# A change to a kernel

A Trainium2 kernel in raw Bass. Each change is traced through the code before it is run; then its result is given, and at the end why.

## The inputs

The reference program's inputs, by name, type and shape:

~~~text
x: float32 [12500, 32]
src: int32 [400000]
dst: int32 [400000]
edge_attr_32: float32 [400000, 32]
L0_gnn_w1_W: float32 [32, 32]
L0_gnn_w1_b: float32 [32]
L0_gnn_w2_W: float32 [32, 32]
L0_gnn_w2_b: float32 [32]
L0_gnn_a: float32 [1, 32]
L2_gnn_W1: float32 [96, 64]
L2_gnn_b1: float32 [64]
L2_gnn_W2: float32 [64, 32]
L2_gnn_b2: float32 [32]
~~~

## The kernel

This version passes the check below. Parts that the changes do not touch are left out, as marked.

~~~python
import concourse.bass as bass
from concourse import mybir
from contextlib import ExitStack
P = 128
N_NODES, N_EDGES, FEAT, HID = 12500, 400000, 32, 64
NH = -(-N_NODES // P)
N_PAD = NH * P
TILES = N_EDGES // P
SUB = 32
BLOCK = 512
N_BLOCKS = -(-(TILES + N_NODES - 1) // BLOCK)
SLOTS = N_BLOCKS * BLOCK
SLOT_COLS = SLOTS // P
PAIR = 2 * SUB
CHUNK = 512
LANES = CHUNK // P
GROUPS = 4
CHUNKS = -(-N_EDGES // CHUNK)
GROUP_CHUNKS = -(-CHUNKS // GROUPS)
GROUP_EDGES = GROUP_CHUNKS * CHUNK
E_PAD = GROUPS * GROUP_EDGES
ATTEND_STEPS, COUNT_SUBS = 4, 10
COUNTED_PAIRS = GROUP_CHUNKS // ATTEND_STEPS * COUNT_SUBS // 2
QUARTER = N_EDGES // GROUPS
STAGES = 3
GROUP = P
# ... lines 27 to 32 stand in the diff
SRC_PIECES = 11
SLOT_BATCH = 31
N_BATCHES = SLOT_COLS // SLOT_BATCH
# ... lines 36 to 41 stand in the diff
f32, bf16, i32, u8 = mybir.dt.float32, mybir.dt.bfloat16, mybir.dt.int32, mybir.dt.uint8
f16, u16 = mybir.dt.float16, mybir.dt.uint16
ALU = mybir.AluOpType
ACT = mybir.ActivationFunctionType
AX = mybir.AxisListType
class Names:
    pass
def rows_of(ap):
    return bass.IndirectOffsetOnAxis(ap=ap, axis=0)
def over_features(ap):
    return ap.unsqueeze(2).to_broadcast([P, ap.shape[1], FEAT])
def prepare_constants(nc, sb, sem, pb, D, S):
# ... lines 54 to 65 left out
    zeroed = sem("const_fills_made")
# ... lines 67 to 76 left out
    with nc.Block() as block:
# ... lines 78 to 104 left out
        def _(act):
            act.wait_ge(zeroed, 1)
            act.dma_start(D.slot_flags[:].rearrange("(p i) o -> p (i o)", p=P),
                          zeros[:, 0:(SLOTS + P) // P].bitcast(i32)).then_inc(flags_zero, 16)
            for s in range(COUNTED_PAIRS, SLOTS // PAIR):
                act.dma_start(D.matrix[s], zeros[:].bitcast(u8)[:, 0:NH * PAIR]).then_inc(rest_zero, 16)
            act.wait_ge(rest_zero, 16 * (SLOTS // PAIR - COUNTED_PAIRS))
        @block.gpsimd
        def _(pool):
# ... lines 114 to 132 left out
            pg.affine_select(out=S.group_pick[:], in_=S.group_pick[:], compare_op=ALU.not_equal, fill=1.0,
                             base=0, pattern=[[-FEAT, GROUPS]], channel_multiplier=1).then_inc(made, 1)
            pool.wait_ge(heads_loaded, 32)
            full = tile_head_cols - 1
            last = TILES - 1 - full * P
# ... lines 138 to 141 left out
            for r in range(tile_head_cols):
                n = P if r < full else last
                pg.indirect_dma_start(out=D.slot_flags[:], out_offset=rows_of(theta[0:n, r:r + 1]),
                                      in_=ones_i[0:n, :], in_offset=None).then_inc(flags_set, 16)
            pool.wait_ge(flags_set, 16 * tile_head_cols)
        @block.vector
        def _(dve):
# ... lines 149 to 155 stand in the diff
            dve.wait_ge(keep_made, 1)
            nc.vector.tensor_scalar(neg[:], keep[:], 1.0, -NEG, ALU.subtract, ALU.mult).then_inc(neg_made, 1)
            dve.wait_ge(made, 2)
            nc.vector.tensor_copy(S.ident_bf[:], S.ident[:])
def prepare_slots_and_nodes(nc, sb, sem, pb, D, S):
    C, B = SLOT_COLS, SLOT_BATCH
# ... lines 162 to 165 left out
    full = N_NODES // P
# ... lines 167 to 177 left out
    whole = sb("whole", [C, P], f32)
# ... lines 179 to 185 left out
    count = sb("count", [P, C], f32)
# ... lines 187 to 209 left out
    multiplied = sem("nodes_multiplied")
# ... lines 211 to 216 left out
    gathered = [sem(f"slots_edges{u}_gathered") for u in range(2)]
# ... lines 218 to 226 left out
    steps = [0]
    def link(ins):
        steps[0] += 1
        ins.then_inc(v, 1)
        nc.vector.wait_ge(v, steps[0])
        return steps[0]
# ... lines 233 to 442 left out
    end, begin = S.stat[:, 1], S.mean_scale[:]
# ... lines 444 to 448 left out
    steps = [0]
    def link(ins):
        steps[0] += 1
        ins.then_inc(v, 1)
        nc.vector.wait_ge(v, steps[0])
        return steps[0]
# ... lines 455 to 482 left out
        def _(act):
            act.wait_ge(v, S.root_at)
            nc.scalar.activation(end, tmp[:], ACT.Sqrt).then_inc(rooted, 1)
# ... lines 486 to 488 left out
    ring = sb("ring", [P, 2, GROUPS, LANES], i32)
# ... lines 490 to 504 left out
    stage = sb("stage", [P, STAGES, NH, PAIR], u8)
# ... lines 506 to 510 left out
    first_listed = sem("attend_first_sources_listed")
    listed = [sem(f"attend_sources{u}_listed") for u in range(2)]
    gathered = [sem(f"attend_rows{u}_gathered") for u in range(2)]
# ... lines 514 to 527 left out
    counted = [sem(f"matrix_sub{u}_quarters_counted") for u in range(2)]
# ... lines 529 to 531 left out
    V = 3
# ... lines 533 to 593 left out
            def one(i, t, is_last):
                for m in SHARE[t]:
                    count(i, m)
                turn_back(i, t)
                if not is_last:
                    turn(*after(i, t))
# ... lines 600 to 644 left out
            def one(i, t, is_last):
                for m in SHARE[t][:-1]:
                    compare(i, m)
                scan_scores(i, t)
                compare(i, SHARE[t][-1])
                scan_sums(i, t)
# ... lines 651 to 738 left out
    T, square, mean, spread = T[:, cols], S.square[:, cols], S.stat[:, 0, cols], S.stat[:, 1, cols]
# ... lines 740 to 748 left out
def take_root(nc, act, S, cols, nth):
    act.wait_ge(S.root_go, nth)
    nc.scalar.activation(S.stat[:, 1, cols], S.stat[:, 1, cols], ACT.Sqrt).then_inc(S.root_done, 1)
def finish_attention(nc, sb, sem, pb, D, S):
    S.square = sb("square_finish_attention", [P, NH, FEAT], f32)
    last = sb("last", [P, NH, Y0_ROW], f32)
    cut = sb("cut", [P, GROUPS - 1, Y0_ROW], f32)
    cut_dst = sb("cut_dst", [P, GROUPS - 1, 2], i32)
# ... lines 757 to 759 left out
    side = sb("side", [P, GROUPS, NH], f32)
    other = sb("other", [P, NH], f32)
    total = sb("total", [P, NH], f32)
    part = sb("part", [P, NH, FEAT], f32)
    cuts = sem("finish0_cuts_loaded")
    gathered = S.slice_gathered
    v = sem("finish0_vector_step")
    weighed = sem("finish0_weighed")
    steps, sided = [0], []
    def link(ins):
        steps[0] += 1
        ins.then_inc(v, 1)
        nc.vector.wait_ge(v, steps[0])
        return steps[0]
    with nc.Block() as block:
        @block.sync
        def _(sp):
            for g in range(GROUPS - 1):
                e = (g + 1) * GROUP_EDGES - 1
                sp.dma_start(cut[:, g, :], D.scan0[e:e + 1, :].to_broadcast([P, Y0_ROW])).then_inc(cuts, 16)
                sp.dma_start(cut_dst[:, g, :], D.dst[e:e + 2].unsqueeze(0).to_broadcast([P, 2])).then_inc(cuts, 16)
        @block.gpsimd
        def _(pool):
            for h in range(NH):
                nc.gpsimd.indirect_dma_start(out=last[:, h, :], out_offset=None, in_=D.scan0[:, :],
                                             in_offset=rows_of(S.last_edge[:, h:h + 1])).then_inc(gathered[h // SLICE], 16)
# ... lines 786 to 822 left out
        def _(act):
            for n, cols in enumerate(STRETCHES):
                act.wait_ge(v, sided[n])
                nc.scalar.activation(side[:, :, cols], side[:, :, cols], ACT.Exp).then_inc(weighed, 1)
                take_root(nc, act, S, cols, n + 1)
def propagate(nc, sb, sem, pb, D, S, name, turn, before, after):
# ... lines 829 to 854 stand in the diff
        eng.wait_ge(loaded[u], uses * 16 + 16)
    def counts_as_bits(nth, side):
        return part[:, nth, side].rearrange("p h t (s w) -> p s h t w", s=GROUP_PAIRS)
    def widen_on_act(k, b, u):
        side = SIDES[0]
        raw_ready(nc.scalar, k, b, u, 0)
        for s in range(GROUP_PAIRS):
            last = nc.scalar.copy(counts_as_bits(u % 2, side)[:, s],
                                  raw[:, u, s, side.start * PAIR:side.stop * PAIR].rearrange("p (h w t) -> p h t w", t=2, w=PAIR // 2))
        last.then_inc(widened[0][u], 1)
    def widen_on_dve(k, b, u):
        side = SIDES[1]
        raw_ready(nc.vector, k, b, u, 1)
        pairs_of = raw[:, u].bitcast(u16)[:, :, side.start * (PAIR // 2):side.stop * (PAIR // 2)].rearrange("p s (h w) -> p s h w", w=PAIR // 2)
# ... lines 869 to 887 stand in the diff
            with sp.Fori(first, first + ROUNDS) as k:
                with sp.Fori(0, N_BLOCKS) as b:
                    for u in range(LANES):
                        uses = sp.snap(sp.to_reg(k * N_BLOCKS + b))
                        sp.wait_ge(S.tables_done, 1)
                        for q in range(len(SIDES)):
                            sp.wait_ge(widened[q][u], uses)
# ... lines 895 to 897 left out
        def _(act):
            def keep_sums(k, b, u):
                n, blocks, _ = place_of(k, b, u)
                if u == 0:
                    act.wait_ge(stored, blocks * 16)
                act.wait_ge(spread, n + 1)
                nc.scalar.copy(whole[:, u], p_whole[:, u, 0:FEAT]).then_inc(kept, 1)
                if u == LANES - 1:
# ... lines 906 to 928 stand in the diff
                n, uses, _ = place_of(k, b, u)
# ... lines 930 to 969 stand in the diff
                column = slice(group, group + 1) if isinstance(group, int) else bass.ds(group, 1)
                numbers = slice(group * P, group * P + P) if isinstance(group, int) else bass.ds(group * P, P)
                nc.vector.tensor_scalar(mask[:, u % 2], rows[:, numbers], S.node_col[:, column], 1.0 / COUNT_UNIT, ALU.is_equal, ALU.mult)
                dve.wait_ge(multiplied[len(SIDES) - 1][u % 2], pairs + 1)
                nc.vector.tensor_reduce(added[:, u % 2], p_dense[:, u, 0:3 * FEAT].rearrange("p (c f) -> p f c", c=3),
                                        AX.X, ALU.add).then_inc(summed_parts, 1)
                dve.wait_ge(summed_parts, n + 1)
# ... lines 977 to 1067 stand in the diff
    STEPS = -(-QUARTER // CHUNK)
    TURNS = STEPS // RING
    last_rows = QUARTER - (STEPS - 1) * CHUNK
    ring = sb("ring2", [P, RING, ROWS], i32)
# ... lines 1072 to 1082 left out
    out = sb("out2", [P, 2, ROWS, FEAT], f32)
    w1 = sb("w1_2", [P, PARTS, HALVES, P], f32)
    w2 = sb("w2_2", [P, HALVES, P], f32)
# ... lines 1086 to 1093 stand in the diff
    flagged = [sem(f"judge_flags{b}_loaded") for b in range(2)]
    src_turned, edges_turned, spaced, held = (sem(f"judge_{what}") for what in (
# ... lines 1096 to 1098 left out
    stored = [sem(f"judge_maxima{u}_stored") for u in range(2)]
# ... lines 1100 to 1115 left out
    def before(it, u, many):
        return (it, u - many) if u >= many else (it - 1, u - many + RING)
    def is_last(it, u):
# ... lines 1119 to 1121 left out
    def await_count(eng, signal, count):
        if not (isinstance(count, int) and count <= 0):
            eng.wait_ge(signal, count)
    def awaited(eng, count):
        return count if isinstance(count, int) else eng.snap(eng.to_reg(count))
    def by_lane(turned):
        return turned.rearrange("p (r l) -> p l r", l=ROWS)
    with nc.Block() as block:
        @block.gpsimd
# ... lines 1131 to 1146 stand in the diff
                for part in range(PARTS):
                    sp.dma_start(w1[rows, part, :, rows],
                                 D.W1[part * FEAT:(part + 1) * FEAT, :].rearrange("f (h j) -> f h j", h=HALVES)).then_inc(w_loaded, 16)
# ... lines 1150 to 1152 left out
            def load(it, u):
                first = it * RING * CHUNK + u * CHUNK
# ... lines 1155 to 1166 left out
            def load_flags(it, b):
# ... lines 1168 to 1171 left out
                first = it * RING * CHUNK + 2 * b * CHUNK
                for flags, kept in ((keep, D.keep), (neg, D.neg)):
                    of_each = kept[stretch(first, (GROUPS - 1) * QUARTER + 2 * CHUNK)]
                    of_each = bass.AP(of_each.tensor, of_each.offset, [[QUARTER, GROUPS], [0, FEAT], [1, 2 * CHUNK]])
                    sp.dma_start(flags[:, 2 * b:2 * b + 2].rearrange("p s c -> p (s c)"), of_each).then_inc(flagged[b], 16)
            def one(it, u):
# ... lines 1178 to 1183 stand in the diff
            def lift(it, u):
                here = it * RING + u
# ... lines 1186 to 1189 left out
                for half in range(HALVES):
                    for part, feat in ((2, attr_feat), (1, dst_feat), (0, src_feat)):
                        last = nc.tensor.matmul(p_hid[:, u % 2, half], w1[:, part, half], feat[:, u % 2],
# ... lines 1193 to 1202 left out
            def one(it, u):
                lift(it, u)
                if not (isinstance(it, int) and it + u == 0):
                    send(*before(it, u, 1))
# ... lines 1207 to 1241 left out
            def one(it, u):
                front(it, u)
                if not (isinstance(it, int) and it * RING + u < 2):
                    top(*before(it, u, 2))
# ... lines 1246 to 1249 left out
        def _(act):
            def list_sources(it, u):
                nc.scalar.copy(ring[:, u], S.src_all[:, stretch(it * (RING * ROWS) + u * ROWS, ROWS)]).then_inc(listed, 1)
            def rectify(it, u):
# ... lines 1254 to 1256 left out
                for half in range(HALVES):
                    last = nc.scalar.activation(hidden[:, u % 2, half], p_hid[:, u % 2, half], ACT.Relu, bias=b1[:, half:half + 1])
                last.then_inc(rectified, 1)
            def store(it, u):
                first = it * RING * CHUNK + u * CHUNK
# ... lines 1262 to 1265 left out
                else:
                    for q in range(GROUPS):
                        act.dma_start(along_quarters(D.scan2, first, used)[q],
                                      of_quarters(out[q * FEAT:q * FEAT + used, u % 2])).then_inc(stored[u % 2], 16)
            def one(it, u):
                if not isinstance(it, int) or it < TURNS - 1:
                    act.wait_ge(gathered[u], it * (16 * ROWS) + 16 * ROWS)
                    list_sources(it + 1, u)
# ... lines 1274 to 1281 stand in the diff
                store(TURNS - 1, u)
            for u in range(2):
                act.wait_ge(stored[u], 16 * (STEPS // 2 + (GROUPS - 1) * u))
def finish_judging(nc, sb, sem, pb, D, S):
    S.square = sb("square_finish_judging", [P, NH, FEAT], f32)
# ... lines 1287 to 1289 left out
    part = sb("part", [P, NH, FEAT], f32)
    CUTS = GROUPS - 1
    more = sb("more", [P, NH, FEAT], f32)
    cut = sb("cut2", [P, CUTS, FEAT], f32)
    cut_dst = sb("cut_dst2", [P, CUTS, 2], i32)
    cut_dst_f = sb("cut_dst2_f", [P, CUTS, 2], f32)
    both = sb("both", [P, 2, NH], f32)
    cut_loaded = sem("finish2_cut_loaded")
# ... lines 1298 to 1304 stand in the diff
        ins.then_inc(v, 1)
        nc.vector.wait_ge(v, steps[0])
        return steps[0]
    with nc.Block() as block:
        @block.sync
        def _(sp):
            sp.dma_start(b2[:], D.b2[:].unsqueeze(0).to_broadcast([P, FEAT])).then_inc(b2_loaded, 16)
            for c in range(CUTS):
                e = (c + 1) * QUARTER - 1
                sp.dma_start(cut[:, c], D.scan2[e:e + 1, :].to_broadcast([P, FEAT])).then_inc(cut_loaded, 16)
                sp.dma_start(cut_dst[:, c], D.dst[e:e + 2].unsqueeze(0).to_broadcast([P, 2])).then_inc(cut_loaded, 16)
        @block.gpsimd
        def _(pool):
            for h in range(NH):
                nc.gpsimd.indirect_dma_start(out=best[:, h, :], out_offset=None, in_=D.scan2[:, :],
                                             in_offset=rows_of(S.last_edge[:, h:h + 1])).then_inc(gathered[h // SLICE], 16)
        @block.vector
        def _(dve):
# ... lines 1323 to 1335 left out
            for n, cols in enumerate(SLICES):
# ... lines 1337 to 1343 left out
                normalize(nc.vector, link, S.work, S, S.x, cols, root + n + 1)
        @block.scalar
# ... lines 1346 to 1360 stand in the diff
    D.w1_W, D.w1_b, D.w2_W, D.w2_b, D.a = w1_W, w1_b, w2_W, w2_b, a
    D.W1, D.b1, D.W2, D.b2 = W1, b1, W2, b2
    def dram(name, shape, dt):
        return nc.dram_tensor(name, shape, dt, kind="Internal").ap()
    D.slot_flags = dram("slot_flags", [SLOTS + P, 1], i32)
    D.edge_table = dram("edge_table", [TILES, 2 * P], i32)
    D.keep = dram("keep_flags", [E_PAD], bf16)
    D.neg = dram("neg_flags", [E_PAD], bf16)
    D.inject = dram("inject", [E_PAD + N_PAD, FEAT], f32)
    D.table0 = dram("table0", [N_PAD, 2 * FEAT], f32)
    D.table2 = dram("table2", [N_PAD, FEAT], f32)
    D.matrix = dram("matrix", [SLOTS // PAIR, P, NH * PAIR], u8)
    D.node_rows = dram("node_rows", [SLOT_COLS, P], u8)
    D.goes_on = dram("groups_go_on", [SLOT_COLS, 1], f32)
    D.scan0 = dram("scan0", [E_PAD, Y0_ROW], f32)
    D.scan2 = dram("scan2", [N_EDGES, FEAT], f32)
    D.slot_sums = dram("slot_sums", [SLOTS, FEAT], f32)
    with ExitStack() as whole:
        def keeper(stack, alloc, prefix=""):
            return lambda name, *spec: stack.enter_context(alloc(prefix + name, *spec))
        sb = keeper(whole, nc.sbuf_tensor)
        sem = keeper(whole, nc.semaphore)
        S = Names()
        S.tables_done = sem("tables_done")
        S.root_go, S.root_done = sem("variance_made"), sem("root_taken")
        S.slice_gathered = [sem(f"ends_of_slice{n}_gathered") for n in range(len(SLICES))]
        S.rows_loaded = sem("propagate_rows_loaded")
        S.raw_loaded, S.group_carried = (
            [sem(f"propagate_{what}{u}") for u in range(RAW_BUFFERS)] for what in ("raw_loaded", "group_carried"))
        S.part_widened, S.part_multiplied = (
# ... lines 1391 to 1399 stand in the diff
        S.before = sb("before", [P, P], f32)
        S.group_pick = sb("group_pick", [P, GROUPS], f32)
        S.ramp_hi = sb("ramp_hi", [P, NH], bf16)
        S.ramp_lo = sb("ramp_lo", [P, P], bf16)
# ... lines 1404 to 1410 stand in the diff
            sb(name, [P, NH], i32) for name in ("last_slot", "last_edge", "first_edge"))
        def stage(build, *more):
            if only and build.__name__ not in only:
                return
            with ExitStack() as local:
                prefix = "_".join([build.__name__, *more[:1], ""])
                build(nc, keeper(local, nc.sbuf_tensor, prefix), sem, keeper(local, nc.psum_tensor, prefix), D, S, *more)
        stages = [lambda: stage(prepare_constants)]
        def matrix():
            with ExitStack() as local:
# ... lines 1421 to 1423 left out
                stage(prepare_ends)
                stage(attend_and_count)
# ... lines 1426 to 1436 stand in the diff
    import numpy as _np
# ... lines 1438 to 1450 left out
~~~

## The check

Each version is built for the chip and then run in the instruction-level simulator with its race detector on. The run must end, and the outputs must be finite and agree with the reference within bounds. A version can fail by a data race, a semaphore race, a deadlock, NaN or inf, wrong values, a read of memory that it has not written, or a refusal by the build. The simulator fills memory that was never written with NaN and refuses most reads of bytes that still belong to an earlier tile.

## Change 1, to the kernel above

~~~diff
--- before.py
+++ after.py
@@ -27,6 +27,7 @@
 N_GROUPS = SLOTS // GROUP
 GROUP_PAIRS = GROUP // PAIR
 SPLIT_AT = 24
+WINDOW = BLOCK // P
 COUNT_UNIT = 2.0 ** -24
 SIDES = (slice(0, SPLIT_AT), slice(SPLIT_AT, NH))
 RAW_BUFFERS = LANES
@@ -36,6 +37,8 @@
 SLICE = 14
 SLICES = [slice(first, first + SLICE) for first in range(0, NH, SLICE)]
 STRETCHES = [slice(0, 3 * SLICE), slice(3 * SLICE, 6 * SLICE), slice(6 * SLICE, NH)]
+READY = [min(N_BLOCKS, -(-(TILES + P * (h + 1)) // BLOCK)) for h in range(NH)]
+WINDOWS = len(set(READY))
 NEG = -1.0e30
 EPS = 1e-5
 Y0_ROW = FEAT + 2
@@ -149,7 +152,7 @@
             nc.vector.memset(zeros[:], 0.0)
             nc.vector.memset(zero_bf[:], 0.0).then_inc(zeroed, 1)
             nc.vector.memset(dst_sb[:, 0:1], -1).then_inc(zeroed, 1)
-            nc.vector.memset(S.src_all[:], 0).then_inc(zeroed, 1)
+            nc.vector.memset(S.src_all, 0).then_inc(zeroed, 1)
             dve.wait_ge(dst_loaded, 32)
             nc.vector.tensor_tensor(keep[:], dst_sb[:, 1:dst_run + 1], dst_sb[:, 0:dst_run],
                                     ALU.is_equal).then_inc(keep_made, 1)
@@ -829,26 +832,49 @@
     ROUNDS = 3
     raw = sb("raw", [P, RAW_BUFFERS, GROUP_PAIRS, NH * PAIR], u8)
     part = sb("part", [P, 2, NH, 2, GROUP // 2], u16)
-    split = sb("split", [P, NH, 3, FEAT], bf16)
+    own_split = sb("split", [P, NH, 3, FEAT], bf16)
     rows = sb("rows", [P, SLOT_COLS * P], u8)
     goes_on = sb("goes_on", [1, SLOT_COLS], f32)
     mask = sb("mask", [P, 2, GROUP], f32)
     added = sb("added", [P, 2, FEAT], f32)
     whole = sb("whole", [P, LANES, FEAT], f32)
-    sums = scaled = S.square = S.base
     p_dense = pb("p_dense", [P, RAW_BUFFERS, 512], f32)
     p_whole = pb("p_whole", [P, RAW_BUFFERS, 512], f32)
+    split_words = NH * 3 * FEAT // 2
+    spare_split = S.spare[:, 0:split_words].bitcast(bf16).rearrange("p (h c f) -> p h c f", c=3, f=FEAT)
+    square = S.spare[:, split_words:split_words + WINDOW * FEAT].rearrange("p (h f) -> p h f", f=FEAT)
     loaded, rows_loaded, widened = S.raw_loaded, S.rows_loaded, S.part_widened
     multiplied, carried = S.part_multiplied, S.group_carried
-    splitted, summed_parts, spread, kept, stored, *gathered = S.group_sems
+    splitted, summed_parts, spread, kept, stored, gathered, normalized, put = S.group_sems
     first = turn * ROUNDS
     v = sem(name + "_vector_step")
-    root = len(STRETCHES) + 1 + turn * (len(SLICES) + 1)
-    steps = [0]
+    begin, end = READY[0], N_BLOCKS
+    columns = {j: slice(READY.index(j), READY.index(j) + READY.count(j)) for j in range(begin, end + 1)}
+    offset = columns[begin + 1].start - (begin + 1) * WINDOW
+    assert all(columns[j] == slice(j * WINDOW + offset, j * WINDOW + offset + WINDOW) for j in range(begin + 1, end))
+    early = columns[end - 1].start
+    many = WINDOWS
+    first_split = turn * (len(SIDES) + (ROUNDS - 1) * many)
+    first_root = len(STRETCHES) + turn * (many + len(SLICES))
+    def split_of(k):
+        return spare_split if (k - first) % 2 else own_split
     def place_of(k, b, u):
         return k * N_GROUPS + b * LANES + u, k * N_BLOCKS + b, k * (N_GROUPS // 2) + b * 2 + u // 2
     def next_of(b, u):
         return (b, u + 1) if u + 1 < LANES else (b + 1, 0)
+    def prior_of(b, u):
+        return (b, u - 1) if u else (b - 1, LANES - 1)
+    def columns_of(j):
+        return columns[j] if isinstance(j, int) else bass.ds(j * WINDOW + offset, WINDOW)
+    def width_of(j):
+        return columns[j].stop - columns[j].start if isinstance(j, int) else WINDOW
+    def gathers_until(k, j):
+        ended = columns[j].stop if isinstance(j, int) else j * WINDOW + (offset + WINDOW)
+        return ended * 16 + k * (16 * NH)
+    def root_of(j):
+        return j + (first_root + 1 - begin)
+    def normalized_until(j):
+        return j + (turn * many + 1 - begin)
     def raw_ready(eng, k, b, u, q):
         _, uses, pairs = place_of(k, b, u)
         eng.wait_ge(multiplied[q][u % 2], pairs)
@@ -869,19 +895,6 @@
         bits = counts_as_bits(u % 2, side)
         nc.vector.tensor_scalar(bits[:, :, :, 0], pairs_of, 255, None, ALU.bitwise_and)
         nc.vector.tensor_scalar(bits[:, :, :, 1], pairs_of, 8, None, ALU.logical_shift_right).then_inc(widened[1][u], 1)
-    def over_groups(eng, k, one, is_last=False):
-        for u in range(LANES):
-            one(k, 0, u, u == 0, False)
-        with eng.Fori(1, N_BLOCKS - 1 if is_last else N_BLOCKS) as b:
-            for u in range(LANES):
-                one(k, b, u, False, False)
-        if is_last:
-            for u in range(LANES):
-                one(k, N_BLOCKS - 1, u, False, u == LANES - 1)
-    def link(ins):
-        steps[0] += 1
-        ins.then_inc(v, 1)
-        nc.vector.wait_ge(v, steps[0])
     with nc.Block() as block:
         @block.sync
         def _(sp):
@@ -906,23 +919,54 @@
                     act.wait_ge(kept, n + 1)
                     act.dma_start(D.slot_sums[bass.ds(b * BLOCK, BLOCK), :].rearrange("(p j) f -> p (j f)", j=LANES),
                                   whole[:].rearrange("p j f -> p (j f)")).then_inc(stored, 16)
-            def one(k, b, u, leads, is_last):
-                if not is_last:
-                    widen_on_act(k, *next_of(b, u))
-                if not leads:
-                    ended = (b, u - 1) if u else (b - 1, LANES - 1)
-                    keep_sums(k, *ended)
-            def round_of(k, is_last):
-                over_groups(act, k, one, is_last)
-                keep_sums(k, N_BLOCKS - 1, LANES - 1)
+            def root(j):
+                act.wait_ge(S.root_go, root_of(j))
+                spread_of = S.stat[:, 1, columns_of(j)]
+                nc.scalar.activation(spread_of, spread_of, ACT.Sqrt).then_inc(S.root_done, 1)
+            def put_out(j):
+                act.wait_ge(normalized, normalized_until(j))
+                full = N_NODES // P
+                if turn and isinstance(j, int) and columns[j].stop > full:
+                    whole_of = slice(columns[j].start, full)
+                    act.dma_start(D.out[full * P:N_NODES, :], S.x[0:N_NODES - full * P, full, :]).then_inc(put, 16)
+                    act.dma_start(D.out[whole_of.start * P:full * P, :].rearrange("(h p) f -> p h f", p=P), S.x[:, whole_of, :]).then_inc(put, 16)
+                    return
+                to = D.out if turn else D.table2
+                nodes = slice(columns[j].start * P, columns[j].stop * P) if isinstance(j, int) else bass.ds(j * (WINDOW * P) + offset * P, WINDOW * P)
+                act.dma_start(to[nodes, :].rearrange("(h p) f -> p h f", p=P), S.x[:, columns_of(j), :]).then_inc(put, 16)
+            def of_block(k, b, is_last=False, done=None):
+                for u in range(LANES):
+                    if not (is_last and u == LANES - 1):
+                        widen_on_act(k, *next_of(b, u))
+                    if not (isinstance(b, int) and b == 0 and u == 0):
+                        keep_sums(k, *prior_of(b, u))
+                    if done is not None and u == 0:
+                        root(done)
+                    if done is not None and u == 2:
+                        put_out(done)
             act.dma_start(rows[:], D.node_rows[:].rearrange("c p -> (c p)").unsqueeze(0).to_broadcast([P, SLOT_COLS * P])).then_inc(rows_loaded, 16)
             act.dma_start(goes_on[:], D.goes_on[:].rearrange("c o -> o c")).then_inc(rows_loaded, 16)
             act.wait_ge(v, 1)
             widen_on_act(first, 0, 0)
-            with act.Fori(first, first + ROUNDS - 1) as k:
-                round_of(k, False)
-            round_of(first + ROUNDS - 1, True)
-            take_root(nc, act, S, slice(0, NH), root)
+            for k in range(first, first + ROUNDS - 1):
+                of_block(k, 0)
+                with act.Fori(1, N_BLOCKS) as b:
+                    of_block(k, b)
+                keep_sums(k, N_BLOCKS - 1, LANES - 1)
+            k = first + ROUNDS - 1
+            of_block(k, 0)
+            with act.Fori(1, begin + 1) as b:
+                of_block(k, b)
+            of_block(k, begin + 1, done=begin)
+            with act.Fori(begin + 2, N_BLOCKS - 1) as b:
+                of_block(k, b, done=b - 1)
+            of_block(k, N_BLOCKS - 1, is_last=True, done=N_BLOCKS - 2)
+            keep_sums(k, N_BLOCKS - 1, LANES - 1)
+            for j in (end - 1, end):
+                root(j)
+                put_out(j)
+            if turn:
+                act.wait_ge(put, 16 * (2 * many + 1))
         @block.tensor
         def _(pe):
             def spread_sums(k, b, u):
@@ -930,40 +974,105 @@
                 pe.wait_ge(S.tables_done, 1)
                 pe.wait_ge(carried[u], uses + 1)
                 nc.tensor.matmul(p_whole[:, u, 0:FEAT], mask[:, u % 2], added[:, u % 2], start=True, stop=True).then_inc(spread, 1)
-            def one(k, b, u, leads, is_last):
+            def multiply(k, u, cols):
+                x = split_of(k)
+                for h in range(cols.start, cols.stop):
+                    last = nc.tensor.matmul(p_dense[:, u, 0:3 * FEAT], part[:, u % 2, h].rearrange("p t w -> p (t w)").bitcast(f16), x[:, h].rearrange("p c f -> p (c f)"),
+                                            start=(h == 0), stop=(h == NH - 1))
+                return last
+            def side_of(k, b, u, q, until=NH):
                 _, uses, _ = place_of(k, b, u)
-                for q, side in enumerate(SIDES):
-                    if leads:
-                        pe.wait_ge(splitted, k * 2 + (q + 1))
-                    pe.wait_ge(widened[q][u], uses + 1)
-                    for h in range(side.start, side.stop):
-                        last = nc.tensor.matmul(p_dense[:, u, 0:3 * FEAT], part[:, u % 2, h].rearrange("p t w -> p (t w)").bitcast(f16), split[:, h].rearrange("p c f -> p (c f)"),
-                                                start=(h == 0), stop=(h == NH - 1))
+                pe.wait_ge(widened[q][u], uses + 1)
+                last = multiply(k, u, slice(SIDES[q].start, min(SIDES[q].stop, until)))
+                if SIDES[q].stop <= until:
                     last.then_inc(multiplied[q][u % 2], 1)
-                    if q == 0 and not leads:
-                        spread_sums(k, *((b, u - 1) if u else (b - 1, LANES - 1)))
-            with pe.Fori(first, first + ROUNDS) as k:
-                over_groups(pe, k, one)
-                spread_sums(k, N_BLOCKS - 1, LANES - 1)
+            def one(k, b, u):
+                side_of(k, b, u, 0)
+                spread_sums(k, *prior_of(b, u))
+                side_of(k, b, u, 1)
+            def first_block(k):
+                for q in range(len(SIDES)):
+                    pe.wait_ge(splitted, first_split + q + 1)
+                    side_of(k, 0, 0, q)
+                for u in range(1, LANES):
+                    one(k, 0, u)
+            def next_block(k):
+                splits = first_split + len(SIDES) + (k - first) * many
+                pe.wait_ge(splitted, splits - 2)
+                side_of(k, 0, 0, 0)
+                spread_sums(k - 1, N_BLOCKS - 1, LANES - 1)
+                side_of(k, 0, 0, 1, early)
+                side_of(k, 0, 1, 0)
+                side_of(k, 0, 1, 1, early)
+                pe.wait_ge(splitted, splits)
+                for u in range(2):
+                    multiply(k, u, slice(early, NH)).then_inc(multiplied[1][u % 2], 1)
+                side_of(k, 0, 2, 0)
+                spread_sums(k, 0, 0)
+                side_of(k, 0, 2, 1)
+                spread_sums(k, 0, 1)
+                one(k, 0, 3)
+            for k in range(first, first + ROUNDS):
+                if k == first:
+                    first_block(k)
+                else:
+                    next_block(k)
+                with pe.Fori(1, N_BLOCKS) as b:
+                    for u in range(LANES):
+                        one(k, b, u)
+            spread_sums(first + ROUNDS - 1, N_BLOCKS - 1, LANES - 1)
         @block.vector
         def _(dve):
-            def split_x(side, follow):
-                x, parts = scaled[:, side], split[:, side]
-                follow(nc.vector.tensor_copy(parts[:, :, 0, :], x))
-                follow(nc.vector.tensor_tensor(x, x, parts[:, :, 0, :], ALU.subtract))
-                follow(nc.vector.tensor_copy(parts[:, :, 1, :], x))
-                follow(nc.vector.tensor_tensor(x, x, parts[:, :, 1, :], ALU.subtract))
+            steps = [0]
+            def stepping(count):
+                done = [0]
+                def step(ins):
+                    done[0] += 1
+                    ins.then_inc(v, 1)
+                    dve.wait_ge(v, count + done[0])
+                return step
+            def counted(many_steps):
+                step = stepping(steps[0])
+                steps[0] += many_steps
+                return step
+            def split_x(k, cols, step):
+                x, parts = S.x[:, cols], split_of(k)[:, cols]
+                step(nc.vector.tensor_copy(parts[:, :, 0, :], x))
+                step(nc.vector.tensor_tensor(x, x, parts[:, :, 0, :], ALU.subtract))
+                step(nc.vector.tensor_copy(parts[:, :, 1, :], x))
+                step(nc.vector.tensor_tensor(x, x, parts[:, :, 1, :], ALU.subtract))
                 nc.vector.tensor_copy(parts[:, :, 2, :], x).then_inc(splitted, 1)
-            link(nc.vector.memset(whole[:], 0.0))
-            if before is None:
-                link(nc.vector.tensor_copy(scaled[:], S.x[:]))
-            else:
-                link(nc.vector.tensor_tensor(scaled[:], S.x[:], over_features(before[:]), ALU.mult))
-            for side in SIDES:
-                split_x(side, link)
-            link(nc.vector.tensor_scalar(S.work[:], S.x[:], 1.25, None, ALU.mult))
-            base = steps[0]
-            V = 2 * (6 if before is None else 7)
+            TAKE, SPLIT, CENTER, FINISH = 2, 4 if before is None else 5, 5, 1
+            def take(k, j, step):
+                cols = columns_of(j)
+                x, work = S.x[:, cols], S.work[:, cols]
+                dve.wait_ge(gathered, gathers_until(k, j))
+                step(nc.vector.tensor_tensor(x, x, over_features(after[:, cols]), ALU.mult))
+                step(nc.vector.scalar_tensor_tensor(work, x, 0.25, work, ALU.mult, ALU.add))
+            def take_and_split(k, j, step):
+                cols = columns_of(j)
+                take(k, j, step)
+                if before is not None:
+                    x = S.x[:, cols]
+                    step(nc.vector.tensor_tensor(x, x, over_features(before[:, cols]), ALU.mult))
+                split_x(k + 1, cols, step)
+            def take_and_center(k, j, step):
+                cols = columns_of(j)
+                take(k, j, step)
+                work, squares = S.work[:, cols], square[:, 0:width_of(j)]
+                mean, variance = S.stat[:, 0, cols], S.stat[:, 1, cols]
+                step(nc.vector.tensor_reduce(mean, work, AX.X, ALU.add))
+                step(nc.vector.tensor_scalar(mean, mean, 1.0 / FEAT, None, ALU.mult))
+                step(nc.vector.tensor_tensor(work, work, over_features(mean), ALU.subtract))
+                step(nc.vector.tensor_tensor(squares, work, work, ALU.mult))
+                step(nc.vector.tensor_reduce(variance, squares, AX.X, ALU.add))
+                nc.vector.tensor_scalar(variance, variance, 1.0 / FEAT, EPS, ALU.mult, ALU.add).then_inc(S.root_go, 1)
+            def finish(j, step):
+                cols = columns_of(j)
+                mean, variance = S.stat[:, 0, cols], S.stat[:, 1, cols]
+                dve.wait_ge(S.root_done, root_of(j))
+                step(nc.vector.reciprocal(mean, variance))
+                nc.vector.tensor_tensor(S.x[:, cols], S.work[:, cols], over_features(mean), ALU.mult).then_inc(normalized, 1)
             def add_group(k, b, u):
                 n, uses, pairs = place_of(k, b, u)
                 group = b * LANES + u
@@ -977,91 +1086,86 @@
                 dve.wait_ge(kept, n)
                 nc.vector.scalar_tensor_tensor(added[0:1, u % 2], whole[0:1, (u - 1) % LANES], goes_on[:, column],
                                                added[0:1, u % 2], ALU.mult, ALU.add).then_inc(carried[u], 1)
-            def one(k, b, u, leads, is_last):
-                if not is_last:
-                    widen_on_dve(k, *next_of(b, u))
+            def one(k, b, u):
+                widen_on_dve(k, *next_of(b, u))
                 add_group(k, b, u)
-            def round_of(k, is_last):
-                done = [0]
-                def step(ins):
-                    done[0] += 1
-                    ins.then_inc(v, 1)
-                    dve.wait_ge(v, k * V + (base + done[0] - first * V))
-                over_groups(dve, k, one, is_last)
-                for n, side in enumerate(SIDES):
-                    columns = side.stop - side.start
-                    dve.wait_ge(gathered[n], k * (16 * columns) + 16 * columns)
-                    dve.wait_ge(splitted, k * 2 + 2)
-                    x = sums[:, side]
-                    step(nc.vector.tensor_tensor(x, x, over_features(after[:, side]), ALU.mult))
-                    step(nc.vector.scalar_tensor_tensor(S.work[:, side], x, 0.25, S.work[:, side], ALU.mult, ALU.add))
-                    if not is_last:
-                        if before is not None:
-                            step(nc.vector.tensor_tensor(x, x, over_features(before[:, side]), ALU.mult))
-                        split_x(side, step)
-                return done[0]
+            def until_first_sums(k):
+                if k > first:
+                    add_group(k, 0, 0)
+                else:
+                    one(k, 0, 0)
+                for u in range(1, LANES):
+                    one(k, 0, u)
+                with dve.Fori(1, begin + 1) as b:
+                    for u in range(LANES):
+                        one(k, b, u)
+            def round_of(k):
+                until_first_sums(k)
+                take_and_split(k, begin, counted(TAKE + SPLIT))
+                with dve.Fori(begin + 1, N_BLOCKS - 1) as b:
+                    for u in range(LANES):
+                        one(k, b, u)
+                    take_and_split(k, b, stepping(b * (TAKE + SPLIT) + (steps[0] - (begin + 1) * (TAKE + SPLIT))))
+                steps[0] += (N_BLOCKS - 2 - begin) * (TAKE + SPLIT)
+                for u in range(LANES):
+                    one(k, N_BLOCKS - 1, u)
+                widen_on_dve(k + 1, 0, 1)
+                for j in (end - 1, end):
+                    take_and_split(k, j, counted(TAKE + SPLIT))
+            def last_round(k):
+                def block(b, step_finish, step_center):
+                    for u in range(LANES):
+                        if isinstance(b, int) and b == N_BLOCKS - 1 and u == LANES - 1:
+                            add_group(k, b, u)
+                        else:
+                            one(k, b, u)
+                        if u == 1:
+                            finish(b - 1, step_finish)
+                    take_and_center(k, b, step_center)
+                until_first_sums(k)
+                each = FINISH + TAKE + CENTER
+                take_and_center(k, begin, counted(TAKE + CENTER))
+                block(begin + 1, counted(FINISH), counted(TAKE + CENTER))
+                with dve.Fori(begin + 2, N_BLOCKS - 1) as b:
+                    count = b * each + (steps[0] - (begin + 2) * each)
+                    block(b, stepping(count), stepping(count + FINISH))
+                steps[0] += (N_BLOCKS - 3 - begin) * each
+                block(N_BLOCKS - 1, counted(FINISH), counted(TAKE + CENTER))
+                finish(end - 1, counted(FINISH))
+                take_and_center(k, end, counted(TAKE + CENTER))
+                finish(end, counted(FINISH))
+            start = counted(2 + 2 * SPLIT)
+            start(nc.vector.memset(whole[:], 0.0))
+            start(nc.vector.tensor_scalar(S.work[:], S.x[:], 1.25, None, ALU.mult))
+            for side in SIDES:
+                if before is not None:
+                    start(nc.vector.tensor_tensor(S.x[:, side], S.x[:, side], over_features(before[:, side]), ALU.mult))
+                split_x(first, side, start)
             widen_on_dve(first, 0, 0)
             dve.wait_ge(rows_loaded, 32 * (turn + 1))
-            with dve.Fori(first, first + ROUNDS - 1) as k:
-                round_of(k, False)
-            steps[0] = base + (ROUNDS - 1) * V + round_of(first + ROUNDS - 1, True)
-            normalize(nc.vector, link, S.work, S, S.x, slice(0, NH), root)
+            for k in range(first, first + ROUNDS - 1):
+                round_of(k)
+            last_round(first + ROUNDS - 1)
         @block.gpsimd
         def _(pool):
-            ready = [min(N_BLOCKS, -(-(TILES + P * (h + 1)) // BLOCK)) for h in range(NH)]
-            with pool.Fori(first, first + ROUNDS) as k:
-                for blocks in sorted(set(ready)):
-                    blocks_stored = pool.snap(pool.to_reg((k * N_BLOCKS + blocks) * 16))
-                    pool.wait_ge(S.tables_done, 1)
-                    pool.wait_ge(stored, blocks_stored)
-                    for h in range(NH):
-                        if ready[h] == blocks:
-                            nc.gpsimd.indirect_dma_start(out=sums[:, h, :], out_offset=None, in_=D.slot_sums[0:blocks * BLOCK, :],
-                                                         in_offset=rows_of(S.last_slot[:, h:h + 1])).then_inc(gathered[0 if h < SPLIT_AT else 1], 16)
-def spread_nodes(nc, sb, sem, pb, D, S):
-    ROWS = 16
-    whole = QUARTER // CHUNK
-    rest = QUARTER - whole * CHUNK
-    stored = sem("spread_table_stored")
-    placed = sem("spread_rows_placed")
-    listed = sem("spread_sources_loaded")
-    cuts_loaded = sem("spread_cut_dst_loaded")
-    cuts_gathered = sem("spread_cut_rows_gathered")
-    cuts_placed = sem("spread_cut_rows_placed")
-    cut_dst = sb("cut_dst", [P, GROUPS], i32)
-    cut_x = sb("cut_x", [P, GROUPS, FEAT], f32)
-    with nc.Block() as block:
-        @block.sync
-        def _(sp):
-            sp.dma_start(D.table2[:, :].rearrange("(h p) f -> p h f", p=P), S.x[:]).then_inc(stored, 16)
-            for q in range(1, GROUPS):
-                sp.dma_start(cut_dst[:, q:q + 1], D.dst[q * QUARTER:q * QUARTER + 1].unsqueeze(0).to_broadcast([P, 1])).then_inc(cuts_loaded, 16)
-            sp.wait_ge(stored, 16)
-            sp.wait_ge(placed, 16 * NH)
-            sp.wait_ge(cuts_gathered, 16 * (GROUPS - 1))
-            for q in range(1, GROUPS):
-                sp.dma_start(D.inject[q * QUARTER:q * QUARTER + 1, :], cut_x[0:1, q, :]).then_inc(cuts_placed, 16)
-            sp.wait_ge(cuts_placed, 16 * (GROUPS - 1))
-        @block.scalar
-        def _(act):
-            for q in range(GROUPS):
-                of_group = D.src[q * QUARTER:(q + 1) * QUARTER]
-                act.dma_start(S.src_all[q * FEAT:(q + 1) * FEAT, 0:whole * ROWS].rearrange("r (k l) -> r k l", l=ROWS),
-                              of_group[0:whole * CHUNK].rearrange("(k r l) -> r k l", l=ROWS, r=FEAT)).then_inc(listed, 16)
-                act.dma_start(S.src_all[q * FEAT:q * FEAT + rest // ROWS, whole * ROWS:(whole + 1) * ROWS],
-                              of_group[whole * CHUNK:].rearrange("(r l) -> r l", l=ROWS)).then_inc(listed, 16)
-            act.wait_ge(listed, 32 * GROUPS)
-        @block.gpsimd
-        def _(pool):
-            for h in range(NH):
-                nc.gpsimd.indirect_dma_start(out=D.inject[:, :], out_offset=rows_of(S.first_edge[:, h:h + 1]),
-                                             in_=S.x[:, h, :], in_offset=None).then_inc(placed, 16)
-            pool.wait_ge(cuts_loaded, 16 * (GROUPS - 1))
-            pool.wait_ge(stored, 16)
-            for q in range(1, GROUPS):
-                nc.gpsimd.indirect_dma_start(out=cut_x[:, q, :], out_offset=None, in_=D.table2[:, :],
-                                             in_offset=rows_of(cut_dst[:, q:q + 1])).then_inc(cuts_gathered, 16)
-            pool.wait_ge(placed, 16 * NH)
+            def spread_rows(j):
+                pool.wait_ge(normalized, normalized_until(j))
+                for h in range(columns[j].start, columns[j].stop):
+                    nc.gpsimd.indirect_dma_start(out=D.inject[:, :], out_offset=rows_of(S.first_edge[:, h:h + 1]),
+                                                 in_=S.x[:, h, :], in_offset=None).then_inc(S.rows_placed, 16)
+            for k in range(first, first + ROUNDS):
+                spreads = turn == 0 and k == first + ROUNDS - 1
+                for j in range(begin, end + 1):
+                    if j > begin:
+                        pool.wait_ge(gathered, gathers_until(k, j - 1))
+                    pool.wait_ge(stored, (k * N_BLOCKS + j) * 16)
+                    for h in range(columns[j].start, columns[j].stop):
+                        nc.gpsimd.indirect_dma_start(out=S.x[:, h, :], out_offset=None, in_=D.slot_sums[0:j * BLOCK, :],
+                                                     in_offset=rows_of(S.last_slot[:, h:h + 1])).then_inc(gathered, 16)
+                    if spreads and j > begin:
+                        spread_rows(j - 1)
+                if spreads:
+                    spread_rows(end)
 def judge_edges(nc, sb, sem, pb, D, S):
     ROWS, HALVES, PARTS = 16, 2, 3
     RING = 4
@@ -1086,8 +1190,15 @@
     b1 = sb("b1_2", [P, HALVES], f32)
     p_hid = pb("p_hid", [P, 2, HALVES, CHUNK], f32)
     p_msg = pb("p_msg", [P, 2, CHUNK], f32)
+    cut_dst = sb("cut_dst", [P, GROUPS], i32)
+    cut_x = sb("cut_x", [P, GROUPS, FEAT], f32)
     begun = sem("judge_first_states_made")
     w_loaded = sem("judge_weights_loaded")
+    cuts_loaded = sem("spread_cut_dst_loaded")
+    cuts_gathered = sem("spread_cut_rows_gathered")
+    cuts_placed = sem("spread_cut_rows_placed")
+    first_listed = sem("judge_first_sources_listed")
+    all_loaded = sem("judge_sources_loaded")
     listed = sem("judge_sources_listed")
     gathered = [sem(f"judge_rows{u}_gathered") for u in range(RING)]
     loaded = [sem(f"judge_edges{u}_loaded") for u in range(RING)]
@@ -1131,16 +1242,24 @@
         def _(pool):
             def gather(it, u):
                 freed = awaited(pool, it * RING + (u - RING + 1))
-                listings = awaited(pool, it * RING + (u + 1))
+                listings = awaited(pool, it * RING + (u + 1 - RING))
                 pool.wait_ge(begun, 1)
                 await_count(pool, src_turned, freed)
                 await_count(pool, listed, listings)
                 for lane in range(ROWS):
                     nc.gpsimd.indirect_dma_start(out=src_rows[:, u, lane, :], out_offset=None, in_=D.table2[:, :],
                                                  in_offset=rows_of(ring[:, u, lane:lane + 1])).then_inc(gathered[u], 16)
+            pool.wait_ge(S.group_sems[-1], 16 * WINDOWS)
+            pool.wait_ge(first_listed, 16 * GROUPS)
+            pool.wait_ge(cuts_loaded, 16 * (GROUPS - 1))
+            for q in range(1, GROUPS):
+                nc.gpsimd.indirect_dma_start(out=cut_x[:, q, :], out_offset=None, in_=D.table2[:, :],
+                                             in_offset=rows_of(cut_dst[:, q:q + 1])).then_inc(cuts_gathered, 16)
             over_steps(pool, gather)
         @block.sync
         def _(sp):
+            for q in range(1, GROUPS):
+                sp.dma_start(cut_dst[:, q:q + 1], D.dst[q * QUARTER:q * QUARTER + 1].unsqueeze(0).to_broadcast([P, 1])).then_inc(cuts_loaded, 16)
             sp.wait_ge(begun, 1)
             for q in range(GROUPS):
                 rows = slice(q * FEAT, (q + 1) * FEAT)
@@ -1178,6 +1297,11 @@
                 load(it, u)
                 if u % 2 == 0:
                     load_flags(it, u // 2)
+            sp.wait_ge(S.rows_placed, 16 * NH)
+            sp.wait_ge(cuts_gathered, 16 * (GROUPS - 1))
+            for q in range(1, GROUPS):
+                sp.dma_start(D.inject[q * QUARTER:q * QUARTER + 1, :], cut_x[0:1, q, :]).then_inc(cuts_placed, 16)
+            sp.wait_ge(cuts_placed, 16 * (GROUPS - 1))
             over_steps(sp, one)
         @block.tensor
         def _(pe):
@@ -1274,8 +1398,17 @@
                 rectify(it, u)
                 if not (isinstance(it, int) and it * RING + u < 2):
                     store(*before(it, u, 2))
-            for u in range(RING):
-                list_sources(0, u)
+            rest = QUARTER - (STEPS - 1) * CHUNK
+            for q in range(GROUPS):
+                act.dma_start(ring[q * FEAT:(q + 1) * FEAT],
+                              D.src[q * QUARTER:q * QUARTER + RING * CHUNK].rearrange("(u r l) -> r u l", l=ROWS, r=FEAT)).then_inc(first_listed, 16)
+            for q in range(GROUPS):
+                of_quarter = D.src[q * QUARTER:(q + 1) * QUARTER]
+                act.dma_start(S.src_all[q * FEAT:(q + 1) * FEAT, 0:(STEPS - 1) * ROWS].rearrange("r (k l) -> r k l", l=ROWS),
+                              of_quarter[0:(STEPS - 1) * CHUNK].rearrange("(k r l) -> r k l", l=ROWS, r=FEAT)).then_inc(all_loaded, 16)
+                act.dma_start(S.src_all[q * FEAT:q * FEAT + rest // ROWS, (STEPS - 1) * ROWS:STEPS * ROWS],
+                              of_quarter[(STEPS - 1) * CHUNK:].rearrange("(r l) -> r l", l=ROWS)).then_inc(all_loaded, 16)
+            act.wait_ge(all_loaded, 32 * GROUPS)
             act.wait_ge(w_loaded, WEIGHTS)
             over_steps(act, one)
             for u in range(RING - 2, RING):
@@ -1298,7 +1431,7 @@
     b2_loaded = sem("finish2_b2_loaded")
     gathered = S.slice_gathered
     v = sem("finish2_vector_step")
-    root = len(STRETCHES) + 1
+    root = len(STRETCHES) + WINDOWS
     steps = [0]
     def link(ins):
         steps[0] += 1
@@ -1346,15 +1479,6 @@
         def _(act):
             for n, cols in enumerate(SLICES):
                 take_root(nc, act, S, cols, root + n + 1)
-def write_out(nc, sem, D, S):
-    stored = sem("output_stored")
-    full = N_NODES // P
-    with nc.Block() as block:
-        @block.sync
-        def _(sp):
-            sp.dma_start(D.out[0:full * P, :].rearrange("(h p) f -> p h f", p=P), S.x[:, 0:full, :]).then_inc(stored, 16)
-            sp.dma_start(D.out[full * P:N_NODES, :], S.x[0:N_NODES - full * P, full, :]).then_inc(stored, 16)
-            sp.wait_ge(stored, 32)
 def graph_layers(nc, x, src, dst, attr, w1_W, w1_b, w2_W, w2_b, a, W1, b1, W2, b2, out, upto=99, only=None):
     D = Names()
     D.x, D.src, D.dst, D.attr, D.out = x, src, dst, attr, out
@@ -1391,9 +1515,12 @@
             [[sem(f"propagate_part{q}_{what}{u}") for u in range(many)] for q in range(len(SIDES))]
             for what, many in (("widened", RAW_BUFFERS), ("multiplied", 2)))
         S.group_sems = [sem("propagate_" + what) for what in (
-            "x_split", "parts_summed", "groups_spread", "groups_kept", "block_stored", "sums0_gathered", "sums1_gathered")]
+            "x_split", "parts_summed", "groups_spread", "groups_kept", "block_stored", "sums_gathered", "columns_normalized", "columns_put_out")]
+        S.rows_placed = sem("spread_rows_placed")
         S.x = sb("x_sb", [P, NH, FEAT], f32)
-        S.base = sb("base", [P, NH, FEAT], f32)
+        S.spare = sb("spare", [P, NH * FEAT + E_PAD // P + 2 * LANES], f32)
+        S.base = S.spare[:, 0:NH * FEAT].rearrange("p (h f) -> p h f", f=FEAT)
+        S.src_all = S.spare[:, NH * FEAT:].bitcast(i32)
         S.stat = sb("stat", [P, 2, NH], f32)
         S.ident = sb("ident", [P, P], f32)
         S.ident_bf = sb("ident_bf", [P, P], bf16)
@@ -1404,7 +1531,6 @@
         S.slot_id = sb("slot_id", [P, SLOT_COLS], f32)
         S.node_col = sb("node_col", [P, SLOT_COLS], f32)
         S.node_id = sb("node_id", [P, NH], f32)
-        S.src_all = sb("src_all", [P, E_PAD // P + 2 * LANES], i32)
         S.has_edges, S.mean_scale, S.norm_scale = (
             sb(name, [P, NH], f32) for name in ("has_edges", "mean_scale", "norm_scale"))
         S.last_slot, S.last_edge, S.first_edge = (
@@ -1426,11 +1552,10 @@
             S.work = sb("work", [P, NH, FEAT], f32)
         stages += [matrix, lambda: stage(finish_attention),
                    lambda: stage(propagate, "mean", 0, None, S.mean_scale),
-                   lambda: stage(spread_nodes), lambda: stage(judge_edges), lambda: stage(finish_judging),
+                   lambda: stage(judge_edges), lambda: stage(finish_judging),
                    lambda: stage(propagate, "norm", 1, S.norm_scale, S.norm_scale)]
         for run in stages[:upto]:
             run()
-        write_out(nc, sem, D, S)
 _INS = ["x", "src", "dst", "edge_attr_32", "L0_gnn_w1_W", "L0_gnn_w1_b", "L0_gnn_w2_W", "L0_gnn_w2_b", "L0_gnn_a",
         "L2_gnn_W1", "L2_gnn_b1", "L2_gnn_W2", "L2_gnn_b2"]
 def kernel(**inputs):
~~~

### Trace

1. Hunks in order.
 - Constants: `WINDOW`, `READY`, `WINDOWS` are new.
 - `prepare_constants`: the memset takes `S.src_all` as a view.
 - `propagate` setup: a second split buffer and `square` lie in `S.spare`; `sums`/`scaled` become `S.x`; window arithmetic and one `gathered` semaphore are new, with `normalized` and `put`.
 - ACT: per-window root and output DMA. PE: `first_block`/`next_block`. DVE: windowed `take`, `split_x`, `center`, `finish`. Pool: gathers per window, plus `spread_rows`.
 - `spread_nodes` is removed and its work moves into `propagate` and `judge_edges`.
 - `finish_judging` gets a new root base; `write_out` is removed; `S.base` and `S.src_all` become views of `S.spare`.

2. Numbers. NH=98, TILES=3125, N_BLOCKS=31, N_GROUPS=124. `READY[0]`=ceil(3253/512)=7, and h=3 gives 8. Window 7 is columns 0..2, window 8 is 3..6, window 30 is 91..94, window 31 is 95..97. So WINDOWS=25, `offset`=3-32=-29, and window j starts at 4j-29: 3 at j=8, 91 at j=30. The assert holds, and `early`=91.

3. Does the shared spare space lose live data? It has 3136+3144=6280 words. The split takes 98*96/2=4704 and `square` ends at 4832. `S.src_all` starts at 3136, so turn 0 destroys its columns 0..1695. Judging reloads columns 0..3119 on every partition, but only 10 partitions per quarter in columns 3120..3135 (160 edges / 16). Those columns are words 6256..6271, above 4832, so the other partitions keep the initialized values they had before. `S.base` was already clobbered by the old `propagate`. Size is unchanged, and no live byte is lost.

4. Split buffers. Round `first` reads `own_split` and writes spare; the next round reverses them. DVE writes split k+1 only after window 7 is gathered in round k, after PE has finished round k-1 in order and DVE has waited on later `multiplied` values. Closed.

5. `splitted` counts: 2 initial + 2*25 = 52 per turn, equal to `first_split` for turn 1. In `next_block`, `splits` = 2+25 for the second round. `splits - 2` covers windows through 29, columns 0..90, exactly what PE reads before `early`.

6. Can the round boundary deadlock? DVE takes window 31 only after `stored` for 31 blocks, which needs `keep_sums(k,30,3)` and so PE's `spread_sums(k-1, N_BLOCKS - 1, LANES - 1)` in `next_block`. Before that, PE waits for `splits - 2`, given by windows through 29, and for `widened[0][0]`, given by ACT in block 30. `carried[3]` comes from DVE's last `add_group`. PE's partial u=1 needs `widened[1][1]`, given by `widen_on_dve(k + 1, 0, 1)` ahead of the last two takes, and the next round starts with a bare `add_group(k,0,0)`, so it is not widened twice. The last split then frees PE. Each `multiplied[1][u]` is incremented once, by the 91..97 tail. The two open accumulations use different banks, and only h=0 has `start`; by the Trainium skill's PSUM page clearing is per bank, so neither harms the other.

7. Rest of block 0: PE does side 0 of u=2, spreads 0, side 1 of u=2, spreads 1. DVE's `widen(0,2)` needs `multiplied[1][0]`, already given; its `add_group(0,1)` needs the kept 0 that PE's spread allows before asking for carried 1. No cycle.

8. Gather races. Pool waits for all of window j-1 before starting j. At j=7 of a new round it has no `gathered` wait, but `stored` at k*31+7 follows PE's wait on all splits, hence DVE's wait for window 31. Increments cannot mix, and the rewrite of `D.slot_sums` block 0 and of `S.x` is ordered by the same chain. The old `dve.wait_ge(splitted, ...)` before overwriting x is also replaced by it.

9. DVE steps. Take and split: 2+4, or 2+5 with `before`. The loop 8..29 has 22 trips, and 31-2-7=22. Last round: center 2+5, finish 1, each=8; the loop 9..29 has 21 trips, and 31-3-7=21. First trip starts at `steps[0]`. In `block(b, counted(FINISH), counted(...))`, evaluation order matches execution order. `square` is reused only after the variance reduce has been waited for.

10. ACT in the last round. `of_block(8, done=7)` waits for the window 7 variance, which DVE makes after block 7 from 7 stored blocks, already issued. At u=2 `put_out(7)` waits for `finish(7)`, which follows DVE's `one(8,1)`; that needs kept(8,0), done at u=1. ACT has also kept (8,1) by then. At the tail, the block 30 store is issued before `root(30)`, so window 31 can follow. `spread_rows(30)` sits after gather 31 and waits only for `finish(30)`, which precedes `take_and_center(31)`. No cycle.

11. Root counts: attention makes 3; turn 0 reaches 28; `finish_judging` starts at 28 and reaches 35; turn 1's `first_root` is 3+32=35. They agree. Normalized: 1..25, then 26..50.

12. `put`: turn 0 gives 25 DMAs, and judging waits for 400. Turn 1 gives 24+2=26, total 51*16=816=16*(2*25+1). The last window writes columns 95, 96 and 84 partitions of column 97. Each output row has one writer, and the final wait replaces `write_out`.

13. Judging. The first `ring` load puts edge u*512+r*16+l at [r,u,l], the same as columns u*16+l. Pool waits 64 on `first_listed`. With four listings gone, `listings` becomes it*4+u-3: for it=1, u=0 this is 1, the first `list_sources(1,0)`. ACT copies only after `all_loaded` reaches 128 and the slot's gather. SP issues `cut_dst` before any wait; the cut gather follows `put`; SP waits `rows_placed` 1568 and cut gathers before the inject rows, then before its steps. `S.x` is not rewritten by any printed line until these waits have passed.

14. Space and rules: judging gains 16+512 bytes in exchange for the removed stage's own; the judging total cannot be formed here. Semaphores: net zero (+1 in `group_sems`, 7 removed, 6 added). New dynamic slices use nonnegative starts (3 at j=8). Register pressure from the extra dynamic offsets on DVE cannot be told from the printed lines.

15. Weighing. No fault follows from the printed code. The riskiest access is the window 31 gather and split against PE's early start of the next round, closed by `pe.wait_ge(splitted, splits)`. The remainder is builder risk in dynamic slices. The forecast is a pass.

Verdict before the run: it passes the check (chance of passing: 80 in 100).

### Result

The version passed the check. It also gave the right result on a Trainium2 chip.

## Why change 1 passed

A near version deadlocked:

~~~text
DeadlockException: Deadlock detected!
simulate(): machine quiescent with 14 timeline(s) still parked — deadlock:
  Core 0: PL waits for ACT, ACT waits for PL.
  The program has branches, so an instruction said to be still to come may never run.
  Core 0: PL is stuck at I-10704 (EventSemaphore, just before kernel.py:1255): propagate_columns_put_out (Sem138) is 400 and must be >= 416. ACT I-13141 (DMACopy, kernel.py:935) would add 16, but comes 251 
~~~

From that version to this one:

~~~diff
--- before.py
+++ after.py
@@ -38,4 +38,6 @@
 SLICES = [slice(first, first + SLICE) for first in range(0, NH, SLICE)]
 STRETCHES = [slice(0, 3 * SLICE), slice(3 * SLICE, 6 * SLICE), slice(6 * SLICE, NH)]
+READY = [min(N_BLOCKS, -(-(TILES + P * (h + 1)) // BLOCK)) for h in range(NH)]
+WINDOWS = len(set(READY))
 NEG = -1.0e30
 EPS = 1e-5
@@ -847,11 +849,10 @@
     first = turn * ROUNDS
     v = sem(name + "_vector_step")
-    ready = [min(N_BLOCKS, -(-(TILES + P * (h + 1)) // BLOCK)) for h in range(NH)]
-    begin, end = ready[0], N_BLOCKS
-    columns = {j: slice(ready.index(j), ready.index(j) + ready.count(j)) for j in range(begin, end + 1)}
+    begin, end = READY[0], N_BLOCKS
+    columns = {j: slice(READY.index(j), READY.index(j) + READY.count(j)) for j in range(begin, end + 1)}
     offset = columns[begin + 1].start - (begin + 1) * WINDOW
     assert all(columns[j] == slice(j * WINDOW + offset, j * WINDOW + offset + WINDOW) for j in range(begin + 1, end))
     early = columns[end - 1].start
-    many = len(columns)
+    many = WINDOWS
     first_split = turn * (len(SIDES) + (ROUNDS - 1) * many)
     first_root = len(STRETCHES) + turn * (many + len(SLICES))
@@ -1249,5 +1250,5 @@
                     nc.gpsimd.indirect_dma_start(out=src_rows[:, u, lane, :], out_offset=None, in_=D.table2[:, :],
                                                  in_offset=rows_of(ring[:, u, lane:lane + 1])).then_inc(gathered[u], 16)
-            pool.wait_ge(S.group_sems[-1], 16 * (N_BLOCKS + 1 - (TILES + P - 1) // BLOCK))
+            pool.wait_ge(S.group_sems[-1], 16 * WINDOWS)
             pool.wait_ge(first_listed, 16 * GROUPS)
             pool.wait_ge(cuts_loaded, 16 * (GROUPS - 1))
@@ -1431,5 +1432,5 @@
     gathered = S.slice_gathered
     v = sem("finish2_vector_step")
-    root = len(STRETCHES) + N_BLOCKS - (TILES + P - 1) // BLOCK
+    root = len(STRETCHES) + WINDOWS
     steps = [0]
     def link(ins):
~~~

The place where the near version broke is the handover from `propagate` to `judge_edges`. Pool may gather from `D.table2` only after every window is out, so its wait must equal the increments that exist by then.

`READY` runs from ceil(3253/512) = 7 to 31, so `WINDOWS` is 25. In turn 0 each window reaches `put_out` once and adds 16 to `put`, 400 in all. `pool.wait_ge(S.group_sems[-1], 16 * WINDOWS)` asks for exactly 400: every store has landed, and nothing more is asked for.

The near version wrote `16 * (N_BLOCKS + 1 - (TILES + P - 1) // BLOCK)`. Here 3252 // 512 = 6, so this is 16 * 26 = 416, one window too many. The message prints the same pair: `propagate_columns_put_out` "is 400 and must be >= 416". The ACT DMACopy that would add 16 is likely a `put_out` of turn 1. ACT cannot reach it, because judging on ACT needs rows that Pool never gathers; the message says that each waits for the other.

The rule comes from the code and the message: a wait must not need an increment that lies behind work the waiter itself enables only after that wait. The other rewritten count was not at fault: the old `root` was 3 + 31 - 6 = 28, and 3 + 25 is also 28.

The trace in hindsight. Step 12 decided it: turn 0 issues 25 DMAs and judging waits for 400, the count that the near version got wrong by 16. Step 2 supplied the 25 windows, and step 11 recounted the root base as 28. Step 15 named the window 31 split as the riskiest access; that is a fair choice, but the near version's fault was in the handover count. The doubts left open in step 14, on the judging space total and on register pressure from the dynamic offsets, rested on unprinted lines or the builder; the pass settles both for this build. The round-boundary order of steps 6 to 8 is confirmed by the simulator's pass, and the correct chip result is a separate run.

To carry over. When a stage is split into windows and a later stage waits on their shared semaphore, count the DMAs of the windows by hand from the list that issues them and compare 16 times that count with the wait. A separate closed form for the same count can be one too high and wait for a store that only a later turn issues.
